# A change to a kernel

A Trainium2 kernel in raw Bass. Each change is traced through the code before it is run; then its result is given, and at the end why.

## The inputs

From the reference program:

~~~python
kernel_name = 'mk_prb_d2_jaxref_r8_d4ea92'
~~~

The reference program's inputs, by name, type and shape:

~~~text
L0_attn_hidden_states: float32 [1, 1024, 512]
L0_attn_up_w: float32 [128, 512]
L0_attn_gate_w: float32 [128, 512]
L0_attn_local_point: float32 [128]
L0_attn_local_approx_output: float32 [512, 128]
L0_attn_fuse_weight: float32 [512, 128, 6]
L0_attn_discount_factor: float32 [6]
L0_attn_ffn_gate_w: float32 [1248, 512]
L0_attn_ffn_up_w: float32 [1248, 512]
L0_attn_ffn_down_w: float32 [512, 1248]
L0_ffn_W_base: float32 [512, 512]
L0_ffn_b_base: float32 [512]
L0_ffn_W_router: float32 [8, 512]
L0_ffn_b_router: float32 [8]
L0_ffn_lora_A: float32 [8, 512, 16]
L0_ffn_lora_B: float32 [8, 16, 512]
L1_attn_W_in: float32 [2048, 512]
L1_attn_conv_w: float32 [1024, 4]
L1_attn_conv_b: float32 [1024]
L1_attn_W_x: float32 [64, 1024]
L1_attn_W_dt: float32 [1024, 32]
L1_attn_b_dt: float32 [1024]
L1_attn_A_log: float32 [1024, 16]
L1_attn_D: float32 [1024]
L1_attn_W_out: float32 [512, 1024]
L1_ffn_w: float32 [512, 512]
L1_ffn_b: float32 [512]
L1_ffn_lora_a: float32 [512, 16]
L1_ffn_lora_b: float32 [16, 512]
~~~

## The kernel

This version passes the check below. Parts that the changes do not touch are left out, as marked.

~~~python
from contextlib import ExitStack
import concourse.bass as bass
from concourse import mybir
F32 = mybir.dt.float32
ALU = mybir.AluOpType
ACT = mybir.ActivationFunctionType
AX_X = mybir.AxisListType.X
P = 128
T = 1024
TB = 256
NB = T // TB
TC = TB // P
H = 512
KH = H // P
F = 1280
NF = F // P
# ... lines 17 to 20 left out
DI = 1024
NJ = DI // P
NS = 16
NH = NS // 2
NK = 2 * NJ
KC = 4
RT = 32
RX = 16
LORA_SCALE = 2.0
A_LOG_MAX = 80.0
SP_OPS = 10
FLOOR = -40.0
CW = 1024
UPG, BASE, GU, WXP, F1, WO, WX = 0, 1, 3, 13, 14, 16, 20
NCHUNK = 24
RING = 4
C_LORA_A, C_LORA_B, C_LAO, C_FUSE = 0, 512, 1024, 1536
C_ROUTER = C_FUSE + G * H
C_ALOG = C_ROUTER + KH * E
C_LA1 = C_ALOG + NJ * NS
C_VEC = C_LA1 + KH * RX
V_LP, V_B0, V_CW, V_CB, V_BDT, V_D, V_B1 = 0, 1, 5, 37, 45, 53, 61
V_DISC, V_BR = 65, 71
# ... lines 44 to 146 stand in the diff
        def bank(name, shape=(P, 2, TB)):
            return ctx.enter_context(nc.psum_tensor(name, list(shape), F32))
        def sem(name):
            return ctx.enter_context(nc.semaphore(name))
# ... lines 151 to 158 stand in the diff
        cm = sb("cm", [P, G])
        nlp = sb("nlp", [P, 1])
        ones8 = sb("ones8", [P, E])
        cum = sb("cum", [P, TC, E])
        x_sb = sb("x_sb", [P, KH, TB])
        xn0 = sb("xn0", [P, KH, TB])
        sq = sb("sq", [P, KH, TB])
# ... lines 166 to 168 left out
        keep = sb("keep", [P, TB])
        q = sb("q", [P, G, TB])
# ... lines 171 to 185 stand in the diff
        xb = sb("xb", [P, TB])
# ... lines 187 to 193 stand in the diff
        c0 = sb("c0", [P, 2, NH])
        hprev = sb("hprev", [P, NJ, NS])
# ... lines 196 to 204 stand in the diff
        mean_w = cst[:, K_MEAN:K_MEAN + P]
        rms_w = cst[:, K_RMS:K_RMS + P]
        inv_k = cst[:, K_INV:K_INV + E]
        lora_a = resw[:, C_LORA_A:C_LORA_A + KH * P].rearrange("p (k m) -> p k m", k=KH)
        lora_b = resw[:, C_LORA_B:C_LORA_B + H]
        lao = resw[:, C_LAO:C_LAO + H]
        fuse = resw[:, C_FUSE:C_FUSE + G * H].rearrange("p (g m) -> p g m", g=G)
        router = resw[:, C_ROUTER:C_ROUTER + KH * E].rearrange("p (k m) -> p k m", k=KH)
        a_log = resw[:, C_ALOG:C_ALOG + NJ * NS]
# ... lines 214 to 224 stand in the diff
        s_gatew = [sem("s_gatew0"), sem("s_gatew1")]
        s_basew, s_f1w, s_wo = sem("s_basew"), sem("s_f1w"), sem("s_wo")
        s_x = sem("s_x")
        s_mean = [sem("s_mean0"), sem("s_mean1")]
        s_xc = [sem("s_xc0"), sem("s_xc1")]
        s_sq = [sem("s_sq0"), sem("s_sq1")]
        s_var = [sem("s_var0"), sem("s_var1")]
        s_rstd = [sem("s_rstd0"), sem("s_rstd1")]
# ... lines 233 to 235 left out
        s_lora, s_wt, s_hw = sem("s_lora"), sem("s_wt"), sem("s_hw")
        s_gu, s_gcl, s_sig, s_silu, s_h, s_down = (sem("s_gu"), sem("s_gcl"), sem("s_sig"), sem("s_silu"),
                                                  sem("s_h"), sem("s_down"))
        s_acc0, s_x1, s_keepx = sem("s_acc0"), sem("s_x1"), sem("s_keepx")
        s_winx, s_xpad, s_conv, s_csig, s_u, s_halo = (sem("s_winx"), sem("s_xpad"), sem("s_conv"), sem("s_csig"),
                                                       sem("s_u"), sem("s_halo"))
        s_ssm, s_ssq, s_rms, s_rr, s_bct = sem("s_ssm"), sem("s_ssq"), sem("s_rms"), sem("s_rr"), sem("s_bct")
        s_bc, s_bce = sem("s_bc"), sem("s_bce")
# ... lines 244 to 255 stand in the diff
            def ring_used(kind, i, c):
                sem_, n = {UPG: (s_ud, c + 1), BASE: (s_basew, 2 * c + i + 1), GU: (s_gu, NF * c + i + 1),
# ... lines 258 to 267 stand in the diff
                    elif kind == "dg_a":
                        after(sp, s_dg, NJ * c + i - 1)
                        sp.dma_start(gate_sb[:, i % 2, :], gate_w[i]).then_inc(s_gatew[i % 2], 16)
                    else:
                        if len(ahead) >= RING:
                            ring_used(*ahead[-RING])
                        slot = first % RING
# ... lines 275 to 299 stand in the diff
            def norm_sum(l, c, out, src):
                for k in range(KH):
                    m = mm(out, mean_w, src[:, k, :], k == 0, k == KH - 1)
                return m
            def step(s, i, c, t):
                if s in ("mean0", "mean1"):
                    l = int(s[-1])
# ... lines 307 to 316 stand in the diff
                    pe.wait_ge(s_sq[l], c + 1)
                    norm_sum(l, c, small[:, 1, :], sq).then_inc(s_var[l], 1)
                elif s == "router":
# ... lines 320 to 342 left out
                elif s == "gu":
                    if i == 0:
                        pe.wait_ge(s_uds, 3 * c + 3)
# ... lines 346 to 360 stand in the diff
                            for mt in range(KH):
                                m = mm(acc[mt // 2][:, mt % 2, :], w[:, k, mt * P:(mt + 1) * P],
                                       xn0[:, 2 * kk + k, :], kk == 0 and k == 0 and mt % 2 == 0, False)
                        m.then_inc(s_basew, 1)
                elif s == "down":
                    pe.wait_ge(s_h, NF * c + i + 1)
                    pe.wait_ge(s_downw[i % 2], 16 * (NF // 2) * c + 16 * (i // 2 + 1))
# ... lines 368 to 386 left out
                elif s == "winx":
                    pe.wait_ge(s_xn[1], c + 1)
# ... lines 389 to 399 stand in the diff
                    w_x = chunk(t).rearrange("p (k m) -> p k m", k=NJ)
                    for k in range(NJ):
                        pe.wait_ge(s_u, NJ * c + k + 1)
                        m = mm(small[:, 0, :], w_x[:, k, :], u[:, k, :], k == 0, k == NJ - 1)
                    m.then_inc(s_ssm, 1)
                elif s == "rms":
# ... lines 406 to 453 stand in the diff
                            for mt in range(KH):
                                m = mm(acc[mt // 2][:, mt % 2, :], w[:, k, mt * P:(mt + 1) * P],
                                       xn1[:, 2 * kk + k, :], kk == 0 and k == 0 and mt % 2 == 0, False)
# ... lines 457 to 473 stand in the diff
            V.memset(hprev[:, :, :], 0.0).then_inc(s_setup_dve, 1)
            V.memset(dA[:, :, :, 0:1], 0.0).then_inc(s_setup_dve, 1)
            V.memset(ones8[:, :], 1.0).then_inc(s_setup_dve, 1)
            V.memset(xpad[:, :, 0:KC - 1], 0.0).then_inc(s_halo, 1)
            dve.wait_ge(s_res, 16 * NRESDMA)
            V.tensor_scalar(negA[:, :, :].rearrange("p j n -> p (j n)"), a_log, A_LOG_MAX, None,
                            ALU.min).then_inc(s_setup_dve, 1)
            V.tensor_scalar(nlp[:, :], vec(V_LP), -1.0, None, ALU.mult).then_inc(s_setup_dve, 1)
            dve.wait_ge(s_setup_act, 2)
            V.tensor_scalar(negA[:, :, :], negA[:, :, :], -1.0, None, ALU.mult).then_inc(s_setup_dve, 1)
            def step(s, i, c, _n):
                if s in ("mean0", "mean1"):
                    l = int(s[-1])
# ... lines 487 to 492 stand in the diff
                                    ALU.subtract).then_inc(s_xc[l], 1)
                elif s in ("var0", "var1"):
# ... lines 495 to 497 left out
                    V.tensor_tensor(xn[:, :, :], xn[:, :, :], rstd[:, :].unsqueeze(1).to_broadcast([P, KH, TB]),
                                    ALU.mult).then_inc(s_xn[l], 1)
                elif s == "router":
                    dve.wait_ge(s_router, c + 1)
                    at = SP_OPS * c
# ... lines 503 to 525 left out
                elif s == "power":
                    dve.wait_ge(s_uds, 3 * c + 3)
                    V.tensor_scalar(keep[:, :], keep[:, :], THD, None, ALU.is_le).then_inc(s_pow, 1)
                    for g in range(G):
                        if g:
                            dve.wait_ge(s_pow, 9 * c + g + 1)
                        V.tensor_tensor(q[:, g, :], q[:, g - 1, :] if g else up[:, :], delta[:, :],
                                        ALU.mult).then_inc(s_pow, 1)
                    for n, g in enumerate(range(MIN_ORDER, G)):
                        dve.wait_ge(s_pow, 9 * c + 7)
                        V.scalar_tensor_tensor(q[:, g, :], q[:, g, :], cm[:, g:g + 1], keep[:, :], ALU.mult,
                                               ALU.mult).then_inc(s_pow, 1)
                elif s == "experts":
                    dve.wait_ge(s_wt, c + 1)
# ... lines 540 to 551 stand in the diff
                    for mt in range(KH):
                        V.scalar_tensor_tensor(x_sb[:, mt, :], acc[mt // 2][:, mt % 2, :], vec(V_B0 + mt),
                                               x_sb[:, mt, :], ALU.add, ALU.add).then_inc(s_x1, 1)
                elif s == "conv":
                    dve.wait_ge(s_xpad, 4 * c + i + 1)
                    after(dve, s_u, NJ * c + 2 * i - 2 if i > 1 else NJ * c)
                    for tap in range(KC + 1):
                        for d in range(2):
# ... lines 560 to 566 left out
                            elif tap < KC:
                                V.scalar_tensor_tensor(acc_, xpad[:, j, tap:tap + TB], vec(V_CW + KC * j + tap),
                                                       acc_, ALU.mult, ALU.add).then_inc(s_conv, 1)
                            else:
                                V.tensor_scalar(acc_, acc_, FLOOR, None, ALU.max).then_inc(s_conv, 1)
                    if i == 3:
                        V.tensor_copy(xpad[:, :, 0:KC - 1], xpad[:, :, TB:TB + KC - 1]).then_inc(s_halo, 1)
                elif s == "rms":
# ... lines 575 to 587 stand in the diff
                    V.tensor_scalar(ww[:, :], ee[:, :], 1.0, None, ALU.add).then_inc(s_w, 1)
                    dve.wait_ge(s_w, 2 * NJ * c + 2 * i + 1)
                    V.scalar_tensor_tensor(ee[:, :], ww[:, :], -1.0, ee[:, :], ALU.add,
                                           ALU.subtract).then_inc(s_w, 1)
                elif s == "dg_c":
                    dve.wait_ge(s_ln, NJ * c + i + 1)
                    V.scalar_tensor_tensor(xb[:, :], xb[:, :], 0.0, ww[:, :], ALU.max, ALU.add).then_inc(s_m, 1)
                elif s == "mul":
# ... lines 596 to 607 stand in the diff
                    dve.wait_ge(s_c0, NK * c + i + 1)
                    dve.wait_ge(s_mul, NK * c + i + 1)
                    V.tensor_tensor(bs[:, i % 4, :, 0:1], bs[:, i % 4, :, 0:1], c0[:, i % 2, :].unsqueeze(2),
                                    ALU.add).then_inc(s_add0, 1)
                elif s == "scan":
                    dve.wait_ge(s_exp, NK * c + i + 1)
                    dve.wait_ge(s_add0, NK * c + i + 1)
# ... lines 615 to 638 stand in the diff
            act.preload_act_table_set("natural_log_exp_and_others")
            act.wait_ge(s_res, 16 * NRESDMA)
            A(cm[:, :], disc, ACT.Exp, scale=-1.0).then_inc(s_setup_act, 1)
            act.wait_ge(s_setup_dve, 4)
            A(negA[:, :, :], negA[:, :, :], ACT.Exp).then_inc(s_setup_act, 1)
            def sigmoid(out, src, sem_, at):
                A(out, src, ACT.Exp, scale=-1.0).then_inc(sem_, 1)
                act.wait_ge(sem_, at + 1)
                A(out, out, ACT.Ln, bias=1.0).then_inc(sem_, 1)
                act.wait_ge(sem_, at + 2)
# ... lines 649 to 662 stand in the diff
                    act.wait_ge(s_var[l], c + 1)
                    A(rstd[:, :], small[:, 1, :], ACT.Ln, bias=cst[:, K_EPS:K_EPS + 1]).then_inc(s_rstd[l], 1)
                    act.wait_ge(s_rstd[l], 2 * c + 1)
                    A(rstd[:, :], rstd[:, :], ACT.Exp, scale=-0.5).then_inc(s_rstd[l], 1)
                elif s == "updelta":
# ... lines 668 to 671 left out
                    A(delta[:, :], pair[0][:, 1, :], ACT.Identity, bias=nlp[:, :]).then_inc(s_uds, 1)
                    A(keep[:, :], pair[0][:, 1, :], ACT.Abs, bias=nlp[:, :]).then_inc(s_uds, 1)
                elif s == "power":
                    act.wait_ge(s_pow, 9 * c + 7)
                    for g in range(MIN_ORDER):
                        A(q[:, g, :], q[:, g, :], ACT.Copy, scale=cm[:, g:g + 1]).then_inc(s_tay, 1)
                elif s == "experts":
                    act.wait_ge(s_lora, c + 1)
# ... lines 680 to 690 stand in the diff
                        act.wait_ge(s_conv, 40 * c + 10 * i + 9 + d)
                        if j >= 2:
                            act.wait_ge(s_u, NJ * c + j - 1)
                        sigmoid(cs[:, d, :], cv[:, j % 4, :], s_csig, 3 * (NJ * c + j))
                elif s == "wx":
                    act.wait_ge(s_ssm, c + 1)
                    A(ssm, small[:, 0, :], ACT.Copy).then_inc(s_ssq, 1)
                    A(sq[:, 0, :], small[:, 0, :], ACT.Square).then_inc(s_ssq, 1)
                elif s == "rms":
                    act.wait_ge(s_rms, c + 1)
                    A(rr, small[:, 1, :], ACT.Ln, bias=cst[:, K_EPS + 1:K_EPS + 2]).then_inc(s_rr, 1)
# ... lines 702 to 715 stand in the diff
                    A(ee[:, :], ee[:, :], ACT.Exp, scale=-1.0).then_inc(s_e, 1)
# ... lines 717 to 765 stand in the diff
                    pool.wait_ge(s_hprev, NK * c + i + 1)
# ... lines 767 to 773 stand in the diff
    import concourse.bacc as _bacc
# ... lines 775 to 777 left out
    def rows(w, k):
        return w.reshape(k, P, -1).transpose(1, 0, 2).reshape(P, -1)
# ... lines 780 to 786 left out
    down = wide(a[_L0A + "ffn_down_w"], F).T
    base, w1, wo = a[_L0F + "W_base"].T, a[_L1F + "w"].T, a[_L1A + "W_out"].T
    w_in = a[_L1A + "W_in"].T
    chunks = np.zeros((NCHUNK, P, CW), f32)
    chunks[UPG] = rows(np.concatenate([a[_L0A + "up_w"].T, a[_L0A + "gate_w"].T], 1), KH)
# ... lines 792 to 796 left out
    chunks[WXP] = rows(wide(a[_L1A + "W_x"].T, P), NJ)
    for i in range(4):
# ... lines 799 to 805 stand in the diff
    res[:, C_LAO:C_LAO + H] = a[_L0A + "local_approx_output"].T
    res[:, C_FUSE:C_FUSE + G * H] = a[_L0A + "fuse_weight"].transpose(1, 2, 0).reshape(P, G * H)
# ... lines 808 to 820 left out
    cst = np.zeros((P, NCONST), f32)
    cst[:, K_ID:K_ID + P] = np.eye(P)
    cst[:, K_MEAN:K_MEAN + P] = 1.0 / H
    for lo, n in ((0, RT), (RT, NS), (RT + NS, NS)):
        cst[lo:lo + n, K_RMS + lo:K_RMS + lo + n] = 1.0 / n
    cst[:, K_INV:K_INV + E] = 1.0 / np.arange(1, E + 1)
# ... lines 827 to 833 stand in the diff
    args = [nc.dram_tensor(k, w.shape, F32, kind="ExternalInput").ap() for k, w in arrays.items()]
    out = nc.dram_tensor("out_t", (P, KH, T), F32, kind="ExternalOutput").ap()
# ... lines 836 to 839 left out
~~~

## The check

Each version is built for the chip and then run in the instruction-level simulator with its race detector on. The run must end, and the outputs must be finite and agree with the reference within bounds. A version can fail by a data race, a semaphore race, a deadlock, NaN or inf, wrong values, a read of memory that it has not written, or a refusal by the build. The simulator fills memory that was never written with NaN and refuses most reads of bytes that still belong to an earlier tile.

## Change 1, to the kernel above

~~~diff
--- before.py
+++ after.py
@@ -44,103 +44,106 @@
 NRES = C_VEC + V_BR + E
 K_ID, K_MEAN, K_RMS, K_INV, K_EPS = 0, 128, 256, 384, 392
 NCONST = 394
-def scan_order():
+def scan_slots():
     slots = []
     for k in range(NK):
-        j, early, late = k // 2, [], []
-        early.append(("add0", k))
+        j = k // 2
+        early = [("add0", k), ("scan", k)]
         if k % 2 == 0 and j + 1 < NJ:
             early.append(("dg_a", j + 1))
+        if k:
+            early.append(("fold", k - 1))
+        early += [("save", k), ("cmul", k)]
         if k + 1 < NK:
             early += [("exp", k + 1), ("mul", k + 1)]
-        early += [("scan", k), ("cmul", k)]
+        late = []
         if k % 2 == 0 and j + 1 < NJ:
             late += [("dg_b", j + 1), ("dg_c", j + 1)]
+        if k % 2 and k < NK - 3 or k == NK - 4:
+            late += [("skip", jj) for jj in ([j] if k < NK - 4 else [NJ - 2, NJ - 1])]
         if k >= 2:
             late.append(("red", k - 2))
             if k % 2:
                 late.append(("fin", (k - 3) // 2))
         slots.append((early, late))
-    slots.append(([("red", NK - 2), ("red", NK - 1), ("fin", NJ - 1)], []))
     return slots
-def layer0_order():
-    out = [("mean0", 0, 4), ("var0", 0, 4), ("router", 0, 4), ("updelta", 0, 8), ("lora", 0, 4), ("power", 0, 0),
-           ("experts", 0, 2), ("gu", 0, 8), ("base", 0, 16), ("gu", 1, 8), ("hmul", 0, 0)]
+SCAN_END = [("fold", NK - 1), ("red", NK - 2), ("red", NK - 1), ("fin", NJ - 1)]
+OUT_STEPS = [("prev", "wout", i, 8, 0) for i in range(4)] + [("prev", "out", 0, 0, 0), ("prev", "store", 0, 0, 0)]
+FFN1_STEPS = [("", "ffn1a", 0, 4, 0), ("", "ffn1", 0, 20, 0), ("", "keepx", 0, 0, 0)]
+def layer0_steps():
+    out = [("xload", 0, 6), ("mean0", 0, 8), ("var0", 0, 8), ("router", 0, 4), ("updelta", 0, 8), ("lora", 0, 4),
+           ("power", 0, 0), ("gu", 0, 8), ("base", 0, 16), ("experts", 0, 2), ("gu", 1, 8), ("gu", 2, 8), ("hmul", 0, 0)]
     for f in range(NF):
-        out.append(("down", f, 4))
-        if f + 2 < NF:
-            out.append(("gu", f + 2, 8))
+        if f + 3 < NF:
+            out.append(("gu", f + 3, 8))
         if f + 1 < NF:
             out.append(("hmul", f + 1, 0))
-    out += [("taylor", 0, 28), ("loraout", 0, 4), ("x1", 0, 0)]
-    return out
-def phase_a(with_layer0):
-    slots, rest = scan_order(), layer0_order() if with_layer0 else []
-    total, done, out = sum(w for _, _, w in rest) or 1, 0, []
-    for k, (early, late) in enumerate(slots):
-        out += early
-        while rest and (done < total * (k + 1) / NK or k >= NK - 1):
-            s, i, w = rest.pop(0)
-            done += w
-            out.append(("next", s, i))
-        out += late
-    return out
-def pre_order():
-    out = []
+        out.append(("down", f, 4))
+    return [("next",) + s + (0,) for s in out + [("taylor", 0, 28), ("loraout", 0, 4), ("x1", 0, 0)]]
+def pre_steps():
+    out = [("mean1", 0, 6, NK - 4), ("var1", 0, 6, 0)]
     for c in range(4):
-        out.append(("winx", c))
+        out.append(("winx", c, 8, 0))
         if c:
-            out.append(("conv", c - 1))
+            out.append(("conv", c - 1, 0, 0))
         if c > 1:
-            out.append(("csilu", c - 2))
-    out += [("conv", 3), ("csilu", 2), ("csilu", 3), ("wx", 0), ("rms", 0), ("dg_a", 0)]
-    out += [("bc", i) for i in range(4)] + [("dg_b", 0), ("dg_c", 0)] + [("bc", i) for i in range(4, 8)]
-    out += [("keepx", 0)]
-    out += [("exp", 0), ("mul", 0)] + [("bc", i) for i in range(8, 16)]
-    return out
-PROLOGUE = ([("next", s, i) for s, i, _ in layer0_order()] + [("next", "mean1", 0), ("next", "var1", 0)]
-            + [("next",) + s for s in pre_order()])
-OUT_STEPS = [("ffn1a", 0), ("ffn1", 0), ("next", "mean1", 0), ("wout", 0), ("wout", 1), ("next", "var1", 0),
-             ("wout", 2), ("wout", 3), ("out", 0)]
-BODY = ([("next", "xload", 0)] + phase_a(True) + OUT_STEPS + [("next",) + s for s in pre_order()] + [("store", 0)])
-LAST = phase_a(False) + [s for s in OUT_STEPS if s[0] != "next"] + [("store", 0)]
+            out.append(("csilu", c - 2, 0, 0))
+    out += [("conv", 3, 0, 0), ("csilu", 2, 0, 0), ("csilu", 3, 4, 0), ("wx", 0, 8, 0), ("rms", 0, 4, 0)]
+    out += [("dg_a", 0, 2, NK - 1), ("bc", 0, 8, 0), ("dg_b", 0, 0, 0), ("bc", 1, 8, 0), ("dg_c", 0, 0, 0),
+            ("exp", 0, 0, 0), ("mul", 0, 0, 0), ("bc", 2, 8, 0), ("bc", 3, 8, 0)]
+    return [("next",) + s for s in out]
+def spread(steps):
+    total, done, out, rest = sum(s[3] for s in steps), 0, [], list(steps)
+    for k, (early, late) in enumerate(scan_slots()):
+        out += [("",) + s for s in early]
+        while rest and rest[0][4] <= k and (done < total * (k + 1) / NK or k == NK - 1):
+            w = rest.pop(0)
+            done += w[3]
+            out.append(w[:3])
+        out += [("",) + s for s in late]
+    assert not rest
+    return out + [("",) + s for s in SCAN_END]
+PROLOGUE = [s[:3] for s in layer0_steps()[1:] + pre_steps()]
+FIRST = spread(FFN1_STEPS + layer0_steps() + pre_steps())
+BODY = spread(OUT_STEPS + FFN1_STEPS + layer0_steps() + pre_steps())
+LAST = spread(OUT_STEPS + FFN1_STEPS) + [("",) + s[1:3] for s in OUT_STEPS]
+WHICH = {"next": 1, "": 0, "prev": -1}
 def streamed(order):
     out = []
-    for s in order:
-        nxt = s[0] == "next"
-        s, i = (s[1:] if nxt else s)[:2]
+    for which, s, i in order:
+        d = WHICH[which]
         if s in ("updelta", "wx"):
-            out.append(({"updelta": UPG, "wx": WXP}[s], 0, nxt))
+            out.append(({"updelta": UPG, "wx": WXP}[s], 0, d))
         elif s in ("base", "ffn1"):
-            out += [({"base": BASE, "ffn1": F1}[s], kk, nxt) for kk in range(2)]
+            out += [({"base": BASE, "ffn1": F1}[s], kk, d) for kk in range(2)]
         elif s in ("gu", "wout", "winx"):
-            out.append(({"gu": GU, "wout": WO, "winx": WX}[s], i, nxt))
+            out.append(({"gu": GU, "wout": WO, "winx": WX}[s], i, d))
         elif s in ("down", "dg_a"):
-            out.append((s, i, nxt))
+            out.append((s, i, d))
     return out
 def in_ring(order):
     return [c for c in streamed(order) if c[0] not in ("down", "dg_a")]
-def run(eng, step):
+def run(eng, stretch):
+    stretch(PROLOGUE, 0, -1, 0)
+    stretch(FIRST, N0, 0, 0)
+    with eng.Fori(1, NB - 1) as b:
+        stretch(BODY, N0 + N1, b, b - 1)
+    stretch(LAST, N0 + N1 + N2 * (NB - 2), NB - 1, 0)
+def stepper(step):
     def stretch(order, first, b, turns):
-        n = first
         for s in order:
-            nxt = s[0] == "next"
-            step(s[-2], s[-1], b + 1 if nxt else b, (n, turns))
-            n += len(in_ring([s]))
-    stretch(PROLOGUE, 0, -1, 0)
-    stretch(BODY, N0, 0, 0)
-    with eng.Fori(1, NB - 1) as b:
-        stretch(BODY, N0, b, b)
-    stretch(LAST, N0 + N1 * (NB - 1), NB - 1, 0)
-N0, N1 = len(in_ring(PROLOGUE)), len(in_ring(BODY))
-assert N1 % RING == 0
+            step(s[1], s[2], b + WHICH[s[0]], (first, turns))
+            first += len(in_ring([s]))
+    return stretch
+N0, N1, N2 = len(in_ring(PROLOGUE)), len(in_ring(FIRST)), len(in_ring(BODY))
+assert N2 % RING == 0 and in_ring(FIRST)[-RING:] == in_ring(BODY)[-RING:]
 def bc_rows(i):
     part, r = i // 4, 2 * (i % 4)
     return (part // 2) * NH + r, part % 2
 def after(eng, sem, n):
     if not isinstance(n, int) or n > 0:
         eng.wait_ge(sem, n)
-def build(nc, xT, chunks, down_w, gate_w, res, wdt, lb1, consts, outT):
+def build(nc, xT, chunks, down_w, gate_w, res, lb1, consts, outT):
     with ExitStack() as ctx:
         def sb(name, shape):
             return ctx.enter_context(nc.sbuf_tensor(name, shape, F32))
@@ -151,8 +154,7 @@
         ring = sb("ring", [P, RING, CW])
         resw = sb("resw", [P, NRES])
         down_sb = sb("down_sb", [P, 2, H])
-        gate_sb = sb("gate_sb", [P, 2, H])
-        wdt_sb = sb("wdt_sb", [RT, DI])
+        gate_sb = sb("gate_sb", [P, 2, H + P])
         lb1_sb = sb("lb1_sb", [RX, H])
         cst = sb("cst", [P, NCONST])
         negA = sb("negA", [P, NJ, NS])
@@ -171,15 +173,15 @@
         z8 = sb("z8", [P, TC, E])
         zs = sb("zs", [P, TC, E])
         tau = sb("tau", [P, TC])
-        wrep = sb("wrep", [P, TC, P])
         hw = sb("hw", [P, TB])
-        gcl = sb("gcl", [P, 2, TB])
-        sig = sb("sig", [P, 2, TB])
+        gcl = sb("gcl", [P, 3, TB])
+        sig = sb("sig", [P, 3, TB])
         h = sb("h", [P, 3, TB])
         xres = sb("xres", [P, KH, TB])
         xn1 = sb("xn1", [P, KH, TB])
         xpad = sb("xpad", [P, NJ, TB + KC - 1])
         u = sb("u", [P, NJ, TB])
+        z = sb("z", [P, NJ, TB])
         bct = sb("bct", [P, TB])
         Bb = sb("Bb", [P, NS, TB])
         Cb = sb("Cb", [P, NS, TB])
@@ -187,7 +189,7 @@
         ee = sb("ee", [P, TB])
         ww = sb("ww", [P, TB])
         gs = sb("gs", [P, TB])
-        gg = sb("gg", [P, 3, TB])
+        gg = sb("gg", [P, 4, TB])
         dt = sb("dt", [P, 2, TB])
         du = sb("du", [P, 2, TB])
         e0 = sb("e0", [P, 2, NS])
@@ -196,9 +198,10 @@
         dA = sb("dA", [P, 2, NH, TB])
         bs = sb("bs", [P, 4, NH, TB])
         fa = sb("fa", [P, TB])
-        ha = sb("ha", [RX, TB])
+        wrep = sig[:, 2, :].rearrange("p (a b) -> p a b", a=TC)
         cv, cs = q[:, 0:4, :], sig
         ssm, rr = h[:, 0, :], h[:, 1, :]
+        ha = hw[0:RX, :]
         def vec(i, rows=P):
             return resw[0:rows, C_VEC + i:C_VEC + i + 1]
         ident = cst[:, K_ID:K_ID + P]
@@ -214,11 +217,11 @@
         la1 = resw[:, C_LA1:C_LA1 + KH * RX].rearrange("p (k m) -> p k m", k=KH)
         disc = resw[:, C_VEC + V_DISC:C_VEC + V_DISC + G]
         b_router = resw[:, C_VEC + V_BR:C_VEC + V_BR + E]
-        pair = [bank("pair0"), bank("pair1")]
+        pair = [bank("pair0"), bank("pair1"), bank("pair2")]
         acc = [bank("acc0"), bank("acc1")]
         ybank = bank("ybank")
         small = bank("small")
-        side = [bank("side0"), bank("side1")]
+        side = bank("side")
         s_res, s_setup_act, s_setup_dve = sem("s_res"), sem("s_setup_act"), sem("s_setup_dve")
         s_chunk = [sem(f"s_chunk{i}") for i in range(RING)]
         s_downw = [sem("s_downw0"), sem("s_downw1")]
@@ -244,12 +247,12 @@
         s_dg, s_xb, s_gcg, s_e, s_w, s_ln, s_m = (sem("s_dg"), sem("s_xb"), sem("s_gcg"), sem("s_e"), sem("s_w"),
                                                   sem("s_ln"), sem("s_m"))
         s_dt, s_du, s_gsig, s_gg = sem("s_dt"), sem("s_du"), sem("s_gsig"), sem("s_gg")
-        s_e0, s_exp, s_c0, s_mul, s_add0, s_scan, s_hprev, s_cmul, s_red, s_fa, s_z = (
+        s_e0, s_exp, s_c0, s_mul, s_add0, s_scan, s_hprev, s_cmul, s_fold, s_skip, s_red, s_fa, s_z = (
             sem("s_e0"), sem("s_exp"), sem("s_c0"), sem("s_mul"), sem("s_add0"), sem("s_scan"), sem("s_hprev"),
-            sem("s_cmul"), sem("s_red"), sem("s_fa"), sem("s_z"))
-        s_ffn1a, s_ha, s_ffn1, s_acc1, s_out, s_store = (sem("s_ffn1a"), sem("s_ha"), sem("s_ffn1"), sem("s_acc1"),
-                                                         sem("s_out"), sem("s_store"))
-        NRESDMA = 4
+            sem("s_cmul"), sem("s_fold"), sem("s_skip"), sem("s_red"), sem("s_fa"), sem("s_z"))
+        s_ffn1a, s_ha, s_ffn1, s_out, s_store = (sem("s_ffn1a"), sem("s_ha"), sem("s_ffn1"), sem("s_out"),
+                                                 sem("s_store"))
+        NRESDMA = 3
         block = ctx.enter_context(nc.Block())
         @block.sync
         def _(sp):
@@ -258,10 +261,10 @@
                            WXP: (s_ssm, c + 1), F1: (s_f1w, 2 * c + i + 1), WO: (s_wo, 4 * c + i + 1),
                            WX: (s_winx, 4 * c + i + 1)}[kind]
                 sp.wait_ge(sem_, n)
-            def load(order, first, b, before):
+            def loads(order, first, b, before):
                 ahead = list(before)
-                for kind, i, nxt in streamed(order):
-                    c = b + 1 if nxt else b
+                for kind, i, d in streamed(order):
+                    c = b + d
                     if kind == "down":
                         after(sp, s_down, NF * c + i - 1)
                         sp.dma_start(down_sb[:, i % 2, :], down_w[i]).then_inc(s_downw[i % 2], 16)
@@ -275,25 +278,21 @@
                         sp.dma_start(ring[:, slot, :], chunks[kind + i]).then_inc(s_chunk[slot], 16)
                         ahead.append((kind, i, c))
                         first += 1
-            def tail(order, b):
-                return [(kind, i, b + 1 if nxt else b) for kind, i, nxt in in_ring(order)][-RING:]
+            def stretch(order, first, b, _turns):
+                before = {id(PROLOGUE): [], id(FIRST): PROLOGUE}.get(id(order), BODY)
+                loads(order, first, b, [(kind, i, b - 1 + d) for kind, i, d in in_ring(before)][-RING:])
             sp.dma_start(x_sb[:, :, :], xT[:, :, 0:TB]).then_inc(s_x, 16)
             sp.dma_start(cst[:, :], consts).then_inc(s_res, 16)
             sp.dma_start(resw[:, :], res).then_inc(s_res, 16)
-            sp.dma_start(wdt_sb[:, :], wdt).then_inc(s_res, 16)
             sp.dma_start(lb1_sb[:, :], lb1).then_inc(s_res, 16)
-            load(PROLOGUE, 0, -1, [])
-            load(BODY, N0, 0, tail(BODY, -1))
-            with sp.Fori(1, NB - 1) as b:
-                load(BODY, N0, b, tail(BODY, b - 1))
-            load(LAST, N0 + N1 * (NB - 1), NB - 1, tail(BODY, NB - 2))
+            run(sp, stretch)
             sp.wait_ge(s_store, 16 * NB)
         @block.tensor
         def _(pe):
             pe.wait_ge(s_res, 16 * NRESDMA)
             def chunk(n, more=0):
                 at = n[0] + more
-                pe.wait_ge(s_chunk[at % RING], 16 * (at // RING + 1) + 16 * (N1 // RING) * n[1])
+                pe.wait_ge(s_chunk[at % RING], 16 * (at // RING + 1) + 16 * (N2 // RING) * n[1])
                 return ring[:, at % RING, :]
             def mm(out, w, x, start, stop):
                 return nc.tensor.matmul(out, w, x, start=start, stop=stop, skip_group_check=True)
@@ -307,10 +306,9 @@
                     src = x_sb
                     if l == 0:
                         pe.wait_ge(s_x, 16 * c + 16)
-                        after(pe, s_bct, c)
+                        after(pe, s_ha, c)
                     else:
                         pe.wait_ge(s_x1, KH * c + KH)
-                        after(pe, s_ha, c)
                     norm_sum(l, c, small[:, 0, :], src).then_inc(s_mean[l], 1)
                 elif s in ("var0", "var1"):
                     l = int(s[-1])
@@ -346,15 +344,15 @@
                     elif i == 1:
                         pe.wait_ge(s_hw, c + 1)
                     else:
-                        pe.wait_ge(s_h, NF * c + i - 1)
+                        after(pe, s_h, NF * c + i - 2 if i > 2 else NF * c)
                     w = chunk(t).rearrange("p (k m) -> p k m", k=KH)
                     for half in range(2):
                         for k in range(KH):
-                            m = mm(pair[i % 2][:, half, :], w[:, k, half * P:(half + 1) * P], xn0[:, k, :],
+                            m = mm(pair[i % 3][:, half, :], w[:, k, half * P:(half + 1) * P], xn0[:, k, :],
                                    k == 0, k == KH - 1)
                     m.then_inc(s_gu, 1)
                 elif s == "base":
-                    after(pe, s_out, KH * c - KH)
+                    after(pe, s_keepx, KH * c)
                     for kk in range(2):
                         w = chunk(t, kk).rearrange("p (k m) -> p k m", k=2)
                         for k in range(2):
@@ -389,11 +387,11 @@
                     if i >= 2:
                         pe.wait_ge(s_xpad, 4 * c + i - 1)
                     else:
-                        after(pe, s_gcg, NJ * c)
+                        pe.wait_ge(s_h, NF * c + NF)
                     w = chunk(t).rearrange("p (k m) -> p k m", k=KH)
                     for half in range(2):
                         for k in range(KH):
-                            m = mm(side[i % 2][:, half, :], w[:, k, half * P:(half + 1) * P], xn1[:, k, :],
+                            m = mm(pair[i % 2][:, half, :], w[:, k, half * P:(half + 1) * P], xn1[:, k, :],
                                    k == 0, k == KH - 1)
                     m.then_inc(s_winx, 1)
                 elif s == "wx":
@@ -406,48 +404,43 @@
                     pe.wait_ge(s_ssq, 2 * c + 2)
                     mm(small[:, 1, :], rms_w, sq[:, 0, :], True, True).then_inc(s_rms, 1)
                 elif s == "bc":
-                    if i < 2:
-                        pe.wait_ge(s_h, NF * c + NF)
-                        pe.wait_ge(s_bct, c + 1)
-                    else:
-                        pe.wait_ge(s_bce, NK * c + i - 1)
-                    for half in range(2):
-                        n, which = bc_rows(i)
-                        row = RT + NS * which + n + half
-                        m = mm(pair[i % 2][:, half, :], cst[:, K_ID + row:K_ID + row + 1].to_broadcast([P, P]),
-                               bct[:, :], True, True)
-                    m.then_inc(s_bc, 1)
+                    for r in range(4 * i, 4 * i + 4):
+                        if r < 2:
+                            pe.wait_ge(s_bct, c + 1)
+                            pe.wait_ge(s_xpad, 4 * c + 4)
+                        else:
+                            pe.wait_ge(s_bce, NK * c + r - 1)
+                        for half in range(2):
+                            n, which = bc_rows(r)
+                            row = RT + NS * which + n + half
+                            m = mm(pair[r % 2][:, half, :],
+                                   cst[:, K_ID + row:K_ID + row + 1].to_broadcast([P, P]), bct[:, :], True, True)
+                        m.then_inc(s_bc, 1)
                 elif s == "dg_a":
                     pe.wait_ge(s_bct, c + 1)
-                    if i < 2:
-                        pe.wait_ge(s_xpad, 4 * c + 4)
-                    else:
-                        pe.wait_ge(s_gcg, NJ * c + i - 1)
-                        pe.wait_ge(s_xb, NJ * c + i - 1)
-                    mm(side[i % 2][:, 0, :], wdt_sb[:, i * P:(i + 1) * P], bct[0:RT, :], True, True)
+                    after(pe, s_gcg, NJ * c + i)
+                    after(pe, s_xb, NJ * c + i)
                     pe.wait_ge(s_gatew[i % 2], 16 * (NJ // 2) * c + 16 * (i // 2 + 1))
+                    mm(side[:, 0, :], gate_sb[0:RT, i % 2, H:H + P], bct[0:RT, :], True, True)
                     for k in range(KH):
-                        m = mm(side[i % 2][:, 1, :], gate_sb[:, i % 2, k * P:(k + 1) * P], xn1[:, k, :],
+                        m = mm(side[:, 1, :], gate_sb[:, i % 2, k * P:(k + 1) * P], xn1[:, k, :],
                                k == 0, k == KH - 1)
                     m.then_inc(s_dg, 1)
                 elif s == "red":
                     j, hn = i // 2, i % 2
-                    pe.wait_ge(s_cmul, NK * c + i + 1)
+                    pe.wait_ge(s_fold, NK * c + i + 1)
                     if hn == 0:
                         after(pe, s_fa, NJ * c + j)
-                    for n in range(NH):
+                    for n in range(NH // 2):
                         m = mm(ybank[:, 0, :], ident, bs[:, i % 4, n, :], hn == 0 and n == 0,
-                               hn == 1 and n == NH - 1)
+                               hn == 1 and n == NH // 2 - 1)
                     m.then_inc(s_red, 1)
                 elif s == "ffn1a":
                     for k in range(KH):
                         m = mm(small[0:RX, 0, :], la1[:, k, :], xn1[:, k, :], k == 0, k == KH - 1)
                     m.then_inc(s_ffn1a, 1)
                 elif s == "ffn1":
-                    if isinstance(c, int) and c == NB - 1:
-                        pe.wait_ge(s_out, KH * c)
-                    else:
-                        pe.wait_ge(s_x1, KH * c + 2 * KH)
+                    after(pe, s_out, KH * c)
                     for kk in range(2):
                         w = chunk(t, kk).rearrange("p (k m) -> p k m", k=2)
                         for k in range(2):
@@ -457,17 +450,21 @@
                         m.then_inc(s_f1w, 1)
                     pe.wait_ge(s_ha, c + 1)
                     for mt in range(KH):
-                        m = mm(acc[mt // 2][:, mt % 2, :], lb1_sb[:, mt * P:(mt + 1) * P], ha[:, :], False, False)
+                        m = mm(acc[mt // 2][:, mt % 2, :], lb1_sb[:, mt * P:(mt + 1) * P], ha, False, True)
                     m.then_inc(s_ffn1, 1)
                 elif s == "wout":
+                    if isinstance(c, int) and c == NB - 1:
+                        pe.wait_ge(s_keepx, KH * c + KH)
+                    else:
+                        pe.wait_ge(s_x1, KH * c + 2 * KH)
                     pe.wait_ge(s_z, NJ * c + 2 * i + 2)
                     w = chunk(t).rearrange("p (k m) -> p k m", k=2)
                     for k in range(2):
                         for mt in range(KH):
-                            m = mm(acc[mt // 2][:, mt % 2, :], w[:, k, mt * P:(mt + 1) * P], u[:, 2 * i + k, :],
-                                   False, i == 3 and k == 1)
+                            m = mm(acc[mt // 2][:, mt % 2, :], w[:, k, mt * P:(mt + 1) * P], z[:, 2 * i + k, :],
+                                   i == 0 and k == 0 and mt % 2 == 0, i == 3 and k == 1)
                     m.then_inc(s_wo, 1)
-            run(pe, step)
+            run(pe, stepper(step))
         @block.vector
         def _(dve):
             V = nc.vector
@@ -487,6 +484,7 @@
                     xn = (xn0, xn1)[l]
                     dve.wait_ge(s_mean[l], c + 1)
                     if l == 1:
+                        after(dve, s_dg, NJ * c)
                         after(dve, s_ffn1, c)
                     V.tensor_tensor(xn[:, :, :], x_sb[:, :, :],
                                     small[:, 0, :].unsqueeze(1).to_broadcast([P, KH, TB]),
@@ -540,12 +538,12 @@
                     V.tensor_tensor(hw[:, :], pair[1][:, 1, :], hw[:, :], ALU.mult).then_inc(s_hw, 1)
                 elif s == "gu":
                     dve.wait_ge(s_gu, NF * c + i + 1)
-                    after(dve, s_h, NF * c + i - 1 if i > 1 else NF * c)
-                    V.tensor_scalar(gcl[:, i % 2, :], pair[i % 2][:, 0, :], FLOOR, None, ALU.max).then_inc(s_gcl, 1)
+                    after(dve, s_h, NF * c + i - 2 if i > 2 else NF * c)
+                    V.tensor_scalar(gcl[:, i % 3, :], pair[i % 3][:, 0, :], FLOOR, None, ALU.max).then_inc(s_gcl, 1)
                 elif s == "hmul":
                     dve.wait_ge(s_silu, NF * c + i + 1)
                     after(dve, s_down, NF * c + i - 2 if i > 2 else NF * c)
-                    V.tensor_tensor(h[:, i % 3, :], gcl[:, i % 2, :], pair[i % 2][:, 1, :],
+                    V.tensor_tensor(h[:, i % 3, :], gcl[:, i % 3, :], pair[i % 3][:, 1, :],
                                     ALU.mult).then_inc(s_h, 1)
                 elif s == "x1":
                     dve.wait_ge(s_acc0, c + 1)
@@ -575,13 +573,16 @@
                     dve.wait_ge(s_rr, 2 * c + 2)
                     V.tensor_tensor(bct[:, :], ssm, rr, ALU.mult).then_inc(s_bct, 1)
                 elif s == "keepx":
-                    after(dve, s_store, 16 * c)
-                    V.tensor_copy(xres[:, :, :], x_sb[:, :, :]).then_inc(s_keepx, 1)
+                    dve.wait_ge(s_ffn1, c + 1)
+                    after(dve, s_out, KH * c)
+                    for mt in range(KH):
+                        V.scalar_tensor_tensor(xres[:, mt, :], acc[mt // 2][:, mt % 2, :], vec(V_B1 + mt),
+                                               x_sb[:, mt, :], ALU.add, ALU.add).then_inc(s_keepx, 1)
                 elif s == "dg_a":
                     dve.wait_ge(s_dg, NJ * c + i + 1)
                     dve.wait_ge(s_xb, NJ * c + i + 1)
-                    after(dve, s_z, NJ * c + i - 2 if i > 2 else NJ * c)
-                    V.tensor_scalar(gg[:, i % 3, :], side[i % 2][:, 1, :], FLOOR, None, ALU.max).then_inc(s_gcg, 1)
+                    after(dve, s_z, NJ * c + i - 3)
+                    V.tensor_scalar(gg[:, i % 4, :], side[:, 1, :], FLOOR, None, ALU.max).then_inc(s_gcg, 1)
                 elif s == "dg_b":
                     dve.wait_ge(s_e, 2 * NJ * c + 2 * i + 2)
                     after(dve, s_m, NJ * c + i)
@@ -596,12 +597,12 @@
                     j, hn = i // 2, i % 2
                     dve.wait_ge(s_du, NJ * c + j + 1)
                     dve.wait_ge(s_bce, NK * c + 8 * hn + 4)
-                    after(dve, s_red, NK * c + i - 3 if i > 3 else NK * c)
+                    after(dve, s_red, NK * c + i - 3)
                     V.tensor_tensor(bs[:, i % 4, :, :], Bb[:, hn * NH:hn * NH + NH, :],
                                     du[:, j % 2, :].unsqueeze(1).to_broadcast([P, NH, TB]),
                                     ALU.mult).then_inc(s_mul, 1)
                     dve.wait_ge(s_e0, NJ * c + j + 1)
-                    after(dve, s_hprev, NK * c)
+                    after(dve, s_hprev, NK * c + i)
                     V.tensor_tensor(c0[:, i % 2, :], e0[:, j % 2, hn * NH:hn * NH + NH],
                                     hprev[:, j, hn * NH:hn * NH + NH], ALU.mult).then_inc(s_c0, 1)
                 elif s == "add0":
@@ -615,24 +616,30 @@
                     flat = bs[:, i % 4, :, :].rearrange("p n t -> p (n t)")
                     V.tensor_tensor_scan(flat, dA[:, i % 2, :, :].rearrange("p n t -> p (n t)"), flat, 0.0, ALU.mult,
                                          ALU.add).then_inc(s_scan, 1)
+                elif s == "save":
                     dve.wait_ge(s_scan, NK * c + i + 1)
                     V.tensor_copy(hprev[:, i // 2, (i % 2) * NH:(i % 2) * NH + NH].unsqueeze(2),
                                   bs[:, i % 4, :, TB - 1:TB]).then_inc(s_hprev, 1)
+                elif s == "fold":
+                    dve.wait_ge(s_cmul, NK * c + i + 1)
+                    half = NH // 2
+                    V.tensor_tensor(bs[:, i % 4, 0:half, :], bs[:, i % 4, 0:half, :], bs[:, i % 4, half:, :],
+                                    ALU.add).then_inc(s_fold, 1)
                 elif s == "fin":
                     dve.wait_ge(s_red, NK * c + 2 * i + 2)
                     after(dve, s_z, NJ * c + i)
-                    V.scalar_tensor_tensor(fa[:, :], u[:, i, :], vec(V_D + i), ybank[:, 0, :], ALU.mult,
-                                           ALU.add).then_inc(s_fa, 1)
+                    dve.wait_ge(s_skip, NJ * c + i + 1)
+                    V.tensor_tensor(fa[:, :], z[:, i, :], ybank[:, 0, :], ALU.add).then_inc(s_fa, 1)
                     dve.wait_ge(s_fa, NJ * c + i + 1)
                     dve.wait_ge(s_gg, NJ * c + i + 1)
-                    V.tensor_tensor(u[:, i, :], fa[:, :], gg[:, i % 3, :], ALU.mult).then_inc(s_z, 1)
+                    V.tensor_tensor(z[:, i, :], fa[:, :], gg[:, i % 4, :], ALU.mult).then_inc(s_z, 1)
                 elif s == "out":
                     dve.wait_ge(s_wo, 4 * c + 4)
-                    dve.wait_ge(s_keepx, c + 1)
+                    dve.wait_ge(s_keepx, KH * c + KH)
                     for mt in range(KH):
-                        V.scalar_tensor_tensor(xres[:, mt, :], acc[mt // 2][:, mt % 2, :], vec(V_B1 + mt),
-                                               xres[:, mt, :], ALU.add, ALU.add).then_inc(s_out, 1)
-            run(dve, step)
+                        V.tensor_tensor(sq[:, mt, :], acc[mt // 2][:, mt % 2, :], xres[:, mt, :],
+                                        ALU.add).then_inc(s_out, 1)
+            run(dve, stepper(step))
         @block.scalar
         def _(act):
             A = nc.scalar.activation
@@ -649,14 +656,16 @@
                 A(out, out, ACT.Exp, scale=-1.0).then_inc(sem_, 1)
             def step(s, i, c, _n):
                 if s == "xload":
-                    act.wait_ge(s_keepx, c)
+                    act.wait_ge(s_keepx, KH * c)
                     act.dma_start(x_sb[:, :, :], xT[:, :, bass.ds(c * TB, TB)]).then_inc(s_x, 16)
                 elif s == "store":
                     act.wait_ge(s_out, KH * c + KH)
-                    act.dma_start(outT[:, :, bass.ds(c * TB, TB)], xres[:, :, :]).then_inc(s_store, 16)
+                    act.dma_start(outT[:, :, bass.ds(c * TB, TB)], sq[:, :, :]).then_inc(s_store, 16)
                 elif s in ("mean0", "mean1"):
                     l = int(s[-1])
                     act.wait_ge(s_xc[l], c + 1)
+                    if l == 0:
+                        after(act, s_store, 16 * c - 16)
                     A(sq[:, :, :], (xn0, xn1)[l][:, :, :], ACT.Square).then_inc(s_sq[l], 1)
                 elif s in ("var0", "var1"):
                     l = int(s[-1])
@@ -680,11 +689,11 @@
                     A(hw[:, :], pair[1][:, 0, :], ACT.Copy).then_inc(s_wt, 1)
                 elif s == "gu":
                     act.wait_ge(s_gcl, NF * c + i + 1)
-                    sigmoid(sig[:, i % 2, :], gcl[:, i % 2, :], s_sig, 3 * (NF * c + i))
+                    sigmoid(sig[:, i % 3, :], gcl[:, i % 3, :], s_sig, 3 * (NF * c + i))
                 elif s == "winx":
                     act.wait_ge(s_winx, 4 * c + i + 1)
                     act.wait_ge(s_halo, c + 1)
-                    A(xpad[:, 2 * i:2 * i + 2, KC - 1:], side[i % 2][:, :, :], ACT.Copy).then_inc(s_xpad, 1)
+                    A(xpad[:, 2 * i:2 * i + 2, KC - 1:], pair[i % 2][:, :, :], ACT.Copy).then_inc(s_xpad, 1)
                 elif s == "csilu":
                     for d in range(2):
                         j = 2 * i + d
@@ -702,14 +711,15 @@
                     act.wait_ge(s_rr, 2 * c + 1)
                     A(rr, rr, ACT.Exp, scale=-0.5).then_inc(s_rr, 1)
                 elif s == "bc":
-                    n, which = bc_rows(i)
-                    act.wait_ge(s_bc, NK * c + i + 1)
-                    after(act, s_cmul if which else s_mul, NK * c)
-                    A((Cb if which else Bb)[:, n:n + 2, :], pair[i % 2][:, :, :], ACT.Copy).then_inc(s_bce, 1)
+                    for r in range(4 * i, 4 * i + 4):
+                        n, which = bc_rows(r)
+                        act.wait_ge(s_bc, NK * c + r + 1)
+                        after(act, s_cmul if which else s_mul, NK * c - 1 + i // 2)
+                        A((Cb if which else Bb)[:, n:n + 2, :], pair[r % 2][:, :, :], ACT.Copy).then_inc(s_bce, 1)
                 elif s == "dg_a":
                     act.wait_ge(s_dg, NJ * c + i + 1)
                     after(act, s_dt, NJ * c + i)
-                    A(xb[:, :], side[i % 2][:, 0, :], ACT.Identity, bias=vec(V_BDT + i)).then_inc(s_xb, 1)
+                    A(xb[:, :], side[:, 0, :], ACT.Identity, bias=vec(V_BDT + i)).then_inc(s_xb, 1)
                     act.wait_ge(s_xb, NJ * c + i + 1)
                     A(ee[:, :], xb[:, :], ACT.Abs).then_inc(s_e, 1)
                     act.wait_ge(s_e, 2 * NJ * c + 2 * i + 1)
@@ -717,49 +727,52 @@
                 elif s == "dg_b":
                     act.wait_ge(s_gcg, NJ * c + i + 1)
                     after(act, s_gg, NJ * c + i)
-                    sigmoid(gs[:, :], gg[:, i % 3, :], s_gsig, 3 * (NJ * c + i))
+                    sigmoid(gs[:, :], gg[:, i % 4, :], s_gsig, 3 * (NJ * c + i))
                 elif s == "dg_c":
                     act.wait_ge(s_w, 2 * NJ * c + 2 * i + 2)
                     A(ww[:, :], ww[:, :], ACT.Ln).then_inc(s_ln, 1)
+                elif s == "skip":
+                    after(act, s_wo, 4 * c)
+                    A(z[:, i, :], u[:, i, :], ACT.Copy, scale=vec(V_D + i)).then_inc(s_skip, 1)
                 elif s == "exp":
                     j, hn = i // 2, i % 2
                     act.wait_ge(s_dt, NJ * c + j + 1)
                     act.wait_ge(s_setup_dve, 6)
                     if hn == 0:
-                        after(act, s_c0, NK * c + 2 * j - 2 if j > 1 else NK * c)
+                        after(act, s_c0, NK * c + 2 * j - 2)
                         A(e0[:, j % 2, :], negA[:, j, :], ACT.Exp, scale=dt[:, j % 2, 0:1]).then_inc(s_e0, 1)
-                    after(act, s_scan, NK * c + i - 1 if i > 1 else NK * c)
+                    after(act, s_scan, NK * c + i - 1)
                     for n in range(NH):
                         m = A(dA[:, i % 2, n, 1:TB], dt[:, j % 2, 1:TB], ACT.Exp,
                               scale=negA[:, j, hn * NH + n:hn * NH + n + 1])
                     m.then_inc(s_exp, 1)
                 elif s == "ffn1a":
                     act.wait_ge(s_ffn1a, c + 1)
-                    A(ha[:, :], small[0:RX, 0, :], ACT.Copy, scale=LORA_SCALE).then_inc(s_ha, 1)
-            run(act, step)
+                    A(ha, small[0:RX, 0, :], ACT.Copy, scale=LORA_SCALE).then_inc(s_ha, 1)
+            run(act, stepper(step))
         @block.gpsimd
         def _(pool):
             TT = nc.gpsimd.tensor_tensor
             def step(s, i, c, _n):
                 if s == "gu":
                     pool.wait_ge(s_sig, 3 * (NF * c + i) + 3)
-                    TT(gcl[:, i % 2, :], gcl[:, i % 2, :], sig[:, i % 2, :], ALU.mult).then_inc(s_silu, 1)
+                    TT(gcl[:, i % 3, :], gcl[:, i % 3, :], sig[:, i % 3, :], ALU.mult).then_inc(s_silu, 1)
                 elif s == "csilu":
-                    after(pool, s_z, NJ * c)
-                    after(pool, s_wo, 4 * c)
+                    after(pool, s_skip, NJ * c)
+                    after(pool, s_du, NJ * c)
                     for d in range(2):
                         j = 2 * i + d
                         pool.wait_ge(s_csig, 3 * (NJ * c + j) + 3)
                         TT(u[:, j, :], cv[:, j % 4, :], cs[:, d, :], ALU.mult).then_inc(s_u, 1)
                 elif s == "dg_b":
                     pool.wait_ge(s_gsig, 3 * (NJ * c + i) + 3)
-                    TT(gg[:, i % 3, :], gg[:, i % 3, :], gs[:, :], ALU.mult).then_inc(s_gg, 1)
+                    TT(gg[:, i % 4, :], gg[:, i % 4, :], gs[:, :], ALU.mult).then_inc(s_gg, 1)
                 elif s == "dg_c":
                     pool.wait_ge(s_m, NJ * c + i + 1)
-                    after(pool, s_exp, NK * c + 2 * i - 2 if i > 1 else NK * c)
+                    after(pool, s_exp, NK * c + 2 * i - 2)
                     TT(dt[:, i % 2, :], xb[:, :], ee[:, :], ALU.subtract).then_inc(s_dt, 1)
                     pool.wait_ge(s_dt, NJ * c + i + 1)
-                    after(pool, s_mul, NK * c + 2 * i - 2 if i > 1 else NK * c)
+                    after(pool, s_mul, NK * c + 2 * i - 2)
                     TT(du[:, i % 2, :], dt[:, i % 2, :], u[:, i, :], ALU.mult).then_inc(s_du, 1)
                 elif s == "cmul":
                     j, hn = i // 2, i % 2
@@ -767,7 +780,7 @@
                     pool.wait_ge(s_bce, NK * c + 8 * hn + 8)
                     TT(bs[:, i % 4, :, :], bs[:, i % 4, :, :], Cb[:, hn * NH:hn * NH + NH, :],
                        ALU.mult).then_inc(s_cmul, 1)
-            run(pool, step)
+            run(pool, stepper(step))
 _L0A, _L0F, _L1A, _L1F = "L0_attn_", "L0_ffn_", "L1_attn_", "L1_ffn_"
 def kernel(**inputs):
     import numpy as np
@@ -799,7 +812,10 @@
         chunks[WO + i] = rows(wo[2 * P * i:2 * P * (i + 1)], 2)
         chunks[WX + i] = rows(w_in[:, 2 * P * i:2 * P * (i + 1)], KH)
     down_w = down.reshape(NF, P, H)
-    gate_w = np.stack([rows(w_in[:, DI + P * j:DI + P * (j + 1)], KH) for j in range(NJ)])
+    gate_w = np.zeros((NJ, P, H + P), f32)
+    for j in range(NJ):
+        gate_w[j, :, :H] = rows(w_in[:, DI + P * j:DI + P * (j + 1)], KH)
+        gate_w[j, :RT, H:] = a[_L1A + "W_dt"][P * j:P * (j + 1)].T
     res = np.zeros((P, NRES), f32)
     res[:, C_LORA_A:C_LORA_A + KH * P] = rows(a[_L0F + "lora_A"].transpose(1, 0, 2).reshape(H, P), KH)
     res[:, C_LORA_B:C_LORA_B + H] = a[_L0F + "lora_B"].reshape(P, H)
@@ -827,7 +843,7 @@
     cst[:, K_EPS], cst[:, K_EPS + 1] = 1e-5, 1e-6
     arrays = {
         "x_t": rows(a[_L0A + "hidden_states"][0].T, KH).reshape(P, KH, T), "chunks": chunks, "down_w": down_w,
-        "gate_w": gate_w, "res": res, "wdt": a[_L1A + "W_dt"].T, "lb1": a[_L1F + "lora_b"], "consts": cst,
+        "gate_w": gate_w, "res": res, "lb1": a[_L1F + "lora_b"], "consts": cst,
     }
     arrays = {k: np.ascontiguousarray(w) for k, w in arrays.items()}
     nc = _bacc.Bacc("TRN2", target_bir_lowering=False, num_devices=1)
~~~

### Trace

1. The diff, in order.
   - The schedule becomes `scan_slots`, `spread`, `FIRST`/`BODY`/`LAST`. `wout`, `out` and `store` move into the next block's scan as "prev". `save`, `fold` and `skip` become steps.
   - `run`/`stepper` take over the ring bookkeeping (N0, N1, N2).
   - W_dt rides in `gate_sb` (H+P columns), and `wdt_sb` goes.
   - `gcl`, `sig` and `pair` get three slots and `gg` four. `z` is new, `wrep` aliases `sig[:,2,:]`, `ha` aliases `hw[0:RX]`.
   - Banks: pair2 is added and side shrinks to one.
   - SP: loads are restructured and NRESDMA becomes 3.
   - PE: waits change in mean, gu, base, winx, bc, dg_a, red, ffn1 and wout.
   - DVE: `keepx` now adds acc to x, `out` writes `sq`, `fold` halves `bs`, `fin` uses `z`.
   - ACT: `store` reads `sq`, mean0 waits s_store, and `skip` writes `z` after s_wo.
   - Pool: `csilu` waits s_skip and s_du; slot indices change.
   - Host: `gate_w` is packed with W_dt.

2. Does PSUM fit? Three pair, two acc, ybank, small and side make 8 tensors of 2*256*4 = 2048 bytes. The Trainium skill's PSUM page gives 8 banks of 2 KiB per partition, so it fits exactly.

3. Does the ring arithmetic hold? BODY streams wout 4, ffn1 2, updelta 1, gu 10, base 2, winx 4, wx 1 = 24, and 24 % 4 = 0. FIRST has 20. Both end in the same winx/wx chunks with d = 1, so the assert passes. LAST starts at N0+N1+2*N2 after body trips b = 1 and 2, which matches.

4. Can slot reuse in `bs` collide? `mul` i waits s_red NK*c+i-3, so red i-4 is complete. In slot k, `mul` k+1 needs red k-3, which is late in slot k-1. For next block's mul 0 in slot 15, red 12 is late in slot 14. Closed by `after(dve, s_red, NK * c + i - 3)`.

5. Can `wrep` and `sig[:,2,:]` meet? ACT writes sig slot 2 first at gu 2, behind s_gcl, which DVE raises after its experts step, which consumes the product of wrep. `ha` overwrites `hw` at ffn1a; PE reads it in ffn1 before its next experts matmuls. No printed line breaks this. The hidden experts lines decide the rest.

6. Weights for BODY: OUT 32, FFN1 24, layer 0 208, pre 94, total 358. In slot 0 the threshold is 358/16 = 22.4, so wout 0, 1, 2 are taken (done 24). In slot 1 it is 44.75, so wout 3, out and store follow. `skip` 0 is late in slot 1 (`k % 2 and k < NK - 3`), after wout 3. Its wait `after(act, s_wo, 4 * c)` therefore names matmuls already placed.

7. Does csilu of the next block run ahead of skip 6 and 7, late in slot 12? mean1 is held until slot 12. In BODY, 264 is done before pre, the threshold is 290.9, and pops end with winx 1 (292). In FIRST the total is 326, the threshold 264.9, and 232 runs to 268 at winx 2. No csilu precedes skip in either, so Pool's s_skip wait can be met.

8. LAST uses `spread(OUT_STEPS + FFN1_STEPS)`, total 32 + 24 = 56, or 3.5 per slot. By hand:
   - k=0: 0 < 3.5, wout 0 (done 8).
   - k=1: 8 < 7 is false, nothing.
   - k=2: 8 < 10.5, wout 1 (16).
   - k=3: 16 < 14 is false.
   - k=4: 16 < 17.5, wout 2 (24).
   - k=5: 24 < 21 is false.
   - k=6: 24 < 24.5, wout 3.

   Yet `skip` 0 still sits late in slot 1.

9. Is the skip wait already met when LAST begins? c = 3, so ACT waits s_wo >= 12. FIRST has no wout; BODY b=1 gives 4 and b=2 gives 8. The missing four come from block 2's wout 0..3 in LAST itself, the last in slot 6. So ACT stops at slot 1's late part until PE reaches slot 6.

10. Can PE reach slot 6 without ACT? ACT work issued before the stop includes dg_a 1 (slot 0) and exp 1 and exp 2 (slots 0, 1). After the stop in ACT's program order come dg_a 2 and exp 3 (slot 2). The Trainium skill states that ScalarE's queue is strict FIFO, and the semaphore wait sits in that stream, so neither is issued.
    - PE slot 2: dg_a 2 waits s_gcg and s_xb >= 26, from dg_a 0 and 1: met. wout 1 needs block 2's s_z: met. red 0 needs fold 0: met.
    - PE slot 3: red 1 needs fold 1, from exp 1: met.
    - PE slot 4, early: dg_a 3 (j=2) runs `after(pe, s_xb, NJ * c + i)` = 27. The 27th s_xb is ACT's dg_a 2, behind skip 0. PE stops here, before wout 2 and wout 3.

    s_wo holds at 8 + 2 = 10, short of 12. ACT waits on PE and PE waits on ACT.

11. Does anything else raise s_xb or s_wo? s_xb is raised only by ACT's dg_a and s_wo only by PE's wout. DVE also sticks at scan 3, lacking exp 3. Nothing can break the cycle, and no timing enters it.

12. A further place: the final `out` (c=3) writes `sq` while store 2's DMA reads it. mean0's s_store wait does not occur in LAST, and `out` waits only s_wo and s_keepx. That is an unordered pair, but it lies after SCAN_END, behind the stuck point.

13. Weighing: slot sharing and ring counts close in the earlier stretches. The cycle in LAST is certain on every schedule and is met before the `sq` overlap of step 12 can execute. The forecast is that FIRST and both BODY trips run, then ACT and PE wait on each other for ever in the final stretch.

Verdict before the run: it deadlocks (chance of passing: 3 in 100).

### Result

The version deadlocked.

~~~text
DeadlockException: Deadlock detected!
simulate(): machine quiescent with 22 timeline(s) still parked — deadlock:
  Core 0: ACT waits for PE, PE waits for DVE, DVE waits for ACT.
  The program has branches, so an instruction said to be still to come may never run.
  Core 0: ACT is stuck at I-6186 (Activation, kernel.py:736): s_wo (Sem113) is 10 and must be >= 12. PE I-2219 (Matmult, kernel.py:298) would add 1, but comes 19 instructions after I-2196, where PE is stuck; 5 more instructions would add to it.
  Core 0: PE is stuck at I-2196 (Matmult, kernel.py:298): s_fold (Sem177) is 49 and must be >= 50. DVE I-4134 (TensorTensor, kernel.py:626) would add 1, but comes 2 instructions after I-4131, where DVE is stuck; 14 more instructions would add to it.
  Core 0: DVE is stuck at I-4131 (EventSemaphore, just before kernel.py:585): s_xb (Sem159) is 26 and must be >= 27. ACT I-6189 (Activation, kernel.py:722) would add 1, but comes 2 instructions after I-6186, where ACT is stuck; 5 more instructions would add to it.
  Core 0: SP is stuck at I-372 (DMACopy, 
~~~

## Why change 1 failed

Another version passed the same check. Against the failing version:

~~~diff
--- before.py
+++ after.py
@@ -92,8 +92,9 @@
     out += [("dg_a", 0, 2, NK - 1), ("bc", 0, 8, 0), ("dg_b", 0, 0, 0), ("bc", 1, 8, 0), ("dg_c", 0, 0, 0),
             ("exp", 0, 0, 0), ("mul", 0, 0, 0), ("bc", 2, 8, 0), ("bc", 3, 8, 0)]
     return [("next",) + s for s in out]
-def spread(steps):
-    total, done, out, rest = sum(s[3] for s in steps), 0, [], list(steps)
+def spread(steps, total=None):
+    done, out, rest = 0, [], list(steps)
+    total = total or sum(s[3] for s in steps)
     for k, (early, late) in enumerate(scan_slots()):
         out += [("",) + s for s in early]
         while rest and rest[0][4] <= k and (done < total * (k + 1) / NK or k == NK - 1):
@@ -106,7 +107,7 @@
 PROLOGUE = [s[:3] for s in layer0_steps()[1:] + pre_steps()]
 FIRST = spread(FFN1_STEPS + layer0_steps() + pre_steps())
 BODY = spread(OUT_STEPS + FFN1_STEPS + layer0_steps() + pre_steps())
-LAST = spread(OUT_STEPS + FFN1_STEPS) + [("",) + s[1:3] for s in OUT_STEPS]
+LAST = spread(OUT_STEPS + FFN1_STEPS, sum(s[3] for s in OUT_STEPS + FFN1_STEPS + layer0_steps() + pre_steps())) + [("",) + s[1:3] for s in OUT_STEPS]
 WHICH = {"next": 1, "": 0, "prev": -1}
 def streamed(order):
     out = []
@@ -636,6 +637,7 @@
                 elif s == "out":
                     dve.wait_ge(s_wo, 4 * c + 4)
                     dve.wait_ge(s_keepx, KH * c + KH)
+                    after(dve, s_store, 16 * c)
                     for mt in range(KH):
                         V.tensor_tensor(sq[:, mt, :], acc[mt // 2][:, mt % 2, :], xres[:, mt, :],
                                         ALU.add).then_inc(s_out, 1)
~~~

The rule comes from the code: an engine runs its waits in list order, so a wait must not stand ahead of the work that feeds its increments.

`skip` 0 sits late in slot 1 and, in block 3, waits `after(act, s_wo, 4 * c)` = 12. BODY supplies 8. The rest are block 2's `wout` steps, which LAST spreads over its own total of 32 + 24 = 56, or 3.5 per slot. They land in slots 0, 2, 4 and 6.

ACT stops at `skip` 0. Its `dg_a` 2 is behind that, so s_xb stays at 24 + 2 = 26. DVE's `dg_a` 2 in slot 2 needs 27, and `fold` 1 follows it in the same slot. PE issues `wout` 0 and 1 (s_wo = 8 + 2 = 10), then stops at `red` 1 in slot 3, needing s_fold 50 and seeing 49. The remaining `wout` steps lie beyond.

The repair passes BODY's total, 32 + 24 + 208 + 94 = 358, to LAST's `spread`. The thresholds become 22.375 and 44.75, so `wout` 0 to 2 fall in slot 0 and `wout` 3 in slot 1, before `skip` 0. This cures the order.

A chip would hang too: the Trainium skill's page on hangs names unsatisfiable semaphore waits as a cause. Not run there.

The trace in hindsight. Steps 8 and 9 decided it: slots 0, 2, 4, 6 against a wait for 12. The s_wo count of 10 agrees with the message.

Step 10 is false at "red 1 needs fold 1, from exp 1: met": `fold` 1 stands behind DVE's `dg_a` 2, so s_fold is 49 of 50. It is false again at "PE stops here, before wout 2 and wout 3", meant of `dg_a` 3 in slot 4: PE stops at `red` 1 in slot 3.

Step 11's "DVE also sticks at scan 3" is false: DVE sticks at `dg_a` 2, s_xb 26 of 27. Step 10's "ACT waits on PE and PE waits on ACT" and step 13's "ACT and PE wait on each other" both omit DVE from the cycle: PE waits for DVE, and DVE waits for ACT.

Step 5 leaned on left-out lines. Step 12's overlap was not run; the passing version closes it with `after(dve, s_store, 16 * c)`.

To carry over. When steps are spread by a share of the list's total weight, recompute the slots for every list, the short last one included, and check that each wait at a fixed slot follows the steps that raise its semaphore, tracing the blockage through every engine in its own issue order.
